# A change to a kernel

A Trainium2 kernel in Tile. Each change is traced through the code before it is run; then its result is given, and at the end why.

## The reference

~~~python
import numpy as np
import jax
import jax.numpy as jnp
def _softmax(x, axis=-1):
    return jax.nn.softmax(x, axis=axis)
def _gelu(x):
    return jax.nn.gelu(x, approximate=True)
def _silu(x):
    return jax.nn.silu(x)
def _sigmoid(x):
    return jax.nn.sigmoid(x)
def _layernorm(x, axis=-1, eps=1e-05):
    m = jnp.mean(x, axis=axis, keepdims=True)
    v = jnp.var(x, axis=axis, keepdims=True)
    return (x - m) / jnp.sqrt(v + eps)
def _scatter_add(tgt, idx, src, axis=0):
    return tgt.at[idx].add(src)
def _segment_sum(src, seg, n):
    return jax.ops.segment_sum(src, seg, n)
kernel_name = 'mk_flamingo_gated_d1_seqx_r8_866368'
def setup_inputs(seed: int=0):
    np.random.seed(seed)
    _w = jnp.asarray
    def _rec_inputs():
        import jax
        import jax.numpy as jnp
        _rk = jax.random.key(seed)
        x = -0.0002928 + 1 * jax.random.normal(jax.random.fold_in(_rk, 1), (8, 256, 128), jnp.float32)
        _lenS = 256 - jax.random.randint(jax.random.fold_in(_rk, 7), (8,), 0, max(1, 256 // 4) + 1, jnp.int32)
        _lenS2 = 1601 - jax.random.randint(jax.random.fold_in(_rk, 8), (8,), 0, max(1, 1601 // 4) + 1, jnp.int32)
        _ctx_1024P = jax.random.normal(jax.random.fold_in(_rk, 11), (8, 16, 128), jnp.float32)
        _ctx_1024c = jax.random.dirichlet(jax.random.fold_in(_rk, 511), 0.3 * jnp.ones((16,), jnp.float32), (8, 1601))
        _ctx_1024t = jnp.einsum('bsk,bkd->bsd', _ctx_1024c, _ctx_1024P)
        _ctx_1024t = _ctx_1024t * jax.lax.rsqrt(jnp.mean(jnp.square(_ctx_1024t)) + 1e-12) * 0.953939
        ctx_1024 = -1.39393e-06 + 0.999914 * (_ctx_1024t + 0.3 * jax.random.normal(jax.random.fold_in(_rk, 611), (8, 1601, 128), jnp.float32))
        _validS = jnp.arange(256)[None, :] < _lenS[:, None]
        _validS2 = jnp.arange(1601)[None, :] < _lenS2[:, None]
        _causal = jnp.tril(jnp.ones((256, 256), dtype=bool))
        mask_BxS2_bf0 = jnp.logical_not(jnp.ones((8, 1601), dtype=bool))
        _g = jax.random.normal(jax.random.fold_in(_rk, 9001), (2, 1), jnp.float32)
        _g = jnp.sign(_g) * jnp.maximum(jnp.abs(_g), 1.0) + (_g == 0) * 1.0
        g_xattn = _g[0]
        g_ffn = _g[1]
        return (x, ctx_1024, mask_BxS2_bf0, g_xattn, g_ffn)
    x, ctx_1024, mask_BxS2_bf0, g_xattn, g_ffn = _rec_inputs()
    def _L0_xattn_setup():
        import jax, jax.numpy as jnp
        import numpy as np
        B, S, D = (2, 256, 128)
        H, DK, DV = (16, 64, 64)
        NEG_INF = -1e+30
        key = jax.random.key(seed)
        ks = jax.random.split(key, 12)
        s = 0.02
        return {'queries': jax.random.normal(ks[0], (B, S, D), jnp.float32), 'keys': jax.random.normal(ks[1], (B, S, D), jnp.float32), 'values': jax.random.normal(ks[2], (B, S, D), jnp.float32), 'mask': jnp.zeros((B, S), dtype=bool), 'Wq': jax.random.normal(ks[3], (D, H * DK), jnp.float32) * s, 'bq': jnp.zeros((H * DK,), jnp.float32), 'Wk': jax.random.normal(ks[4], (D, H * DK), jnp.float32) * s, 'bk': jnp.zeros((H * DK,), jnp.float32), 'Wv': jax.random.normal(ks[5], (D, H * DV), jnp.float32) * s, 'bv': jnp.zeros((H * DV,), jnp.float32), 'Wo': jax.random.normal(ks[6], (H * DV, D), jnp.float32) * s, 'bo': jnp.zeros((D,), jnp.float32)}
    _L0_xattn_all = _L0_xattn_setup()
    _L0_xattn_in = {k: v for k, v in _L0_xattn_all.items() if k in ('Wq', 'bq', 'Wk', 'bk', 'Wv', 'bv', 'Wo', 'bo')}
    del _L0_xattn_all
    def _L0_ffn_setup():
        import jax, jax.numpy as jnp
        import numpy as np
        E, D, H = (8, 128, 512)
        B, S = (4, 512)
        TEMPERATURE = 1.0
        key = jax.random.key(seed)
        ks = jax.random.split(key, 7)
        sc = 0.02
        return {'x': jax.random.normal(ks[0], (B, S, D), dtype=jnp.float32), 'W1': jax.random.normal(ks[1], (E, D, H), dtype=jnp.float32) * sc, 'b1': jax.random.normal(ks[2], (E, H), dtype=jnp.float32) * sc, 'W2': jax.random.normal(ks[3], (E, H, D), dtype=jnp.float32) * sc, 'b2': jax.random.normal(ks[4], (E, D), dtype=jnp.float32) * sc, 'Wr': jax.random.normal(ks[5], (D, E), dtype=jnp.float32) * sc, 'br': jax.random.normal(ks[6], (E,), dtype=jnp.float32) * sc}
    _L0_ffn_all = _L0_ffn_setup()
    _L0_ffn_in = {k: v for k, v in _L0_ffn_all.items() if k in ('W1', 'b1', 'W2', 'b2', 'Wr', 'br')}
    del _L0_ffn_all
    return {'x': x, 'ctx_1024': ctx_1024, 'mask_BxS2_bf0': mask_BxS2_bf0, 'g_xattn': g_xattn, 'g_ffn': g_ffn, 'L0_xattn_Wq': _L0_xattn_in['Wq'], 'L0_xattn_bq': _L0_xattn_in['bq'], 'L0_xattn_Wk': _L0_xattn_in['Wk'], 'L0_xattn_bk': _L0_xattn_in['bk'], 'L0_xattn_Wv': _L0_xattn_in['Wv'], 'L0_xattn_bv': _L0_xattn_in['bv'], 'L0_xattn_Wo': _L0_xattn_in['Wo'], 'L0_xattn_bo': _L0_xattn_in['bo'], 'L0_ffn_W1': _L0_ffn_in['W1'], 'L0_ffn_b1': _L0_ffn_in['b1'], 'L0_ffn_W2': _L0_ffn_in['W2'], 'L0_ffn_b2': _L0_ffn_in['b2'], 'L0_ffn_Wr': _L0_ffn_in['Wr'], 'L0_ffn_br': _L0_ffn_in['br']}
def reference(x, ctx_1024, mask_BxS2_bf0, g_xattn, g_ffn, L0_xattn_Wq, L0_xattn_bq, L0_xattn_Wk, L0_xattn_bk, L0_xattn_Wv, L0_xattn_bv, L0_xattn_Wo, L0_xattn_bo, L0_ffn_W1, L0_ffn_b1, L0_ffn_W2, L0_ffn_b2, L0_ffn_Wr, L0_ffn_br):
    import jax
    import jax.numpy as jnp
    def _L0_xattn_ref(queries, keys, values, mask, Wq, bq, Wk, bk, Wv, bv, Wo, bo):
        import jax, jax.numpy as jnp
        import numpy as np
        B, S, D = (2, 256, 128)
        H, DK, DV = (16, 64, 64)
        NEG_INF = -1e+30
        b, sq, _ = queries.shape
        sk = keys.shape[1]
        q = (queries @ Wq + bq).reshape(b, sq, H, DK).transpose(0, 2, 1, 3)
        k = (keys @ Wk + bk).reshape(b, sk, H, DK).transpose(0, 2, 1, 3)
        v = (values @ Wv + bv).reshape(b, sk, H, DV).transpose(0, 2, 1, 3)
        scores = jnp.einsum('bhqd,bhkd->bhqk', q, k) / jnp.sqrt(jnp.float32(DK))
        scores = jnp.where(mask[:, None, None, :], NEG_INF, scores)
        causal = jnp.triu(jnp.ones((sq, sk), dtype=bool), k=1)
        scores = jnp.where(causal[None, None], NEG_INF, scores)
        attn = jax.nn.softmax(scores, axis=-1)
        out = jnp.einsum('bhqk,bhkd->bhqd', attn, v)
        out = out.transpose(0, 2, 1, 3).reshape(b, sq, H * DV)
        return out @ Wo + bo
    def _L0_ffn_ref(x, W1, b1, W2, b2, Wr, br):
        import jax, jax.numpy as jnp
        import numpy as np
        E, D, H = (8, 128, 512)
        B, S = (4, 512)
        TEMPERATURE = 1.0
        routing_logits = (x @ Wr + br) / TEMPERATURE
        routing_probs = jax.nn.softmax(routing_logits, axis=-1)
        indices = jnp.argmax(routing_probs, axis=-1)
        out = jnp.zeros_like(x)
        num_experts = W1.shape[0]
        for i in range(num_experts):
            mask = (indices == i).astype(x.dtype)[..., None]
            xi = x * mask
            h = jax.nn.relu(xi @ W1[i] + b1[i])
            out = out + (h @ W2[i] + b2[i])
        return out
    x = x + jnp.tanh(g_xattn[0]) * _L0_xattn_ref(_layernorm(x, axis=-1), ctx_1024, ctx_1024, mask_BxS2_bf0, L0_xattn_Wq, L0_xattn_bq, L0_xattn_Wk, L0_xattn_bk, L0_xattn_Wv, L0_xattn_bv, L0_xattn_Wo, L0_xattn_bo)
    x = x + jnp.tanh(g_ffn[0]) * _L0_ffn_ref(_layernorm(x, axis=-1), L0_ffn_W1, L0_ffn_b1, L0_ffn_W2, L0_ffn_b2, L0_ffn_Wr, L0_ffn_br)
    return x
_drawn_inputs = setup_inputs
def setup_inputs(seed=0):
    import zlib
    import numpy as np
    out = dict(_drawn_inputs(seed))
    spreads = {'L0_xattn_bq': (0.0, 0.8),
     'L0_xattn_bk': (0.0, 0.8),
     'L0_xattn_bv': (0.0, 0.1),
     'L0_xattn_bo': (0.0, 0.1)}
    factors = {'L0_xattn_Wq': 8.0, 'L0_xattn_Wk': 8.0, 'L0_ffn_b1': 3.915, 'L0_ffn_br': 2.689}
    for name, (base, spread) in spreads.items():
        noise = np.random.default_rng([zlib.crc32(name.encode()), seed]).standard_normal(out[name].shape)
        drawn = base * np.exp(spread * noise) if base else spread * noise
        out[name] = jnp.asarray(drawn.astype(out[name].dtype))
    for name, factor in factors.items():
        out[name] = (out[name] * factor).astype(out[name].dtype)
    return out
~~~

## The kernel

This version passes the check below.

~~~python
from contextlib import ExitStack
import concourse.bass as bass
import concourse.tile as tile
from concourse import mybir
from concourse.masks import make_identity
from concourse._compat import with_exitstack
F32 = mybir.dt.float32
BF16 = mybir.dt.bfloat16
U8 = mybir.dt.uint8
I32 = mybir.dt.int32
AF = mybir.ActivationFunctionType
ALU = mybir.AluOpType
AX = mybir.AxisListType
PSUM = bass.MemoryType.PSUM
P = 128
B, S, D = 8, 256, 128
SK = 1601
H, DK = 16, 64
E, FF = 8, 512
NPAIR = B // 2
NC = H // 2
NHC = FF // P
EPS = 1e-5
NEG = -1e30
NEG_ALL = -1e29
N = B * S
NT = N // P
NDYN = NT - 1
ROW = 264
WROW = 1156
AT_C, AT_B1 = FF, FF + D
U0, K0, K1, U1, SW = 1, 2, 130, 386, 387
@with_exitstack
def tile_gated_xattn_moe(
    ctx: ExitStack,
    tc: tile.TileContext,
    x, cx, mask, g_x, g_f, wq, bq, wk, bk, wv, bv, wo, bo, w1, b1, w2, b2, wr, br, out,
):
    nc = tc.nc
    const = ctx.enter_context(tc.tile_pool(name="const", bufs=1))
    p1 = ctx.enter_context(tc.tile_pool(name="p1", bufs=1))
    p2 = ctx.enter_context(tc.tile_pool(name="p2", bufs=2))
    p4 = ctx.enter_context(tc.tile_pool(name="p4", bufs=4))
    p5 = ctx.enter_context(tc.tile_pool(name="p5", bufs=5))
    ps_s = ctx.enter_context(tc.tile_pool(name="ps_s", bufs=2, space=PSUM))
    ps_t = ctx.enter_context(tc.tile_pool(name="ps_t", bufs=2, space=PSUM))
    ps_m = ctx.enter_context(tc.tile_pool(name="ps_m", bufs=2, space=PSUM))
    dram = ctx.enter_context(tc.tile_pool(name="dram", bufs=1, space=bass.MemoryType.DRAM))
    def misc(name):
        return ps_m.tile([P, 512], F32, tag="misc", name=name)
    def free_order(ins, key):
        tc.declare_no_dep(ins.ins, group=key, reason="rows of their own")
        tc.add_to_no_dep_group(key, ins.ins)
    x_sb = [const.tile([P, 4, D], F32, name=f"x_{p}") for p in range(NPAIR)]
    c_sb = [const.tile([P, 4, D], F32, name=f"c_{p}") for p in range(NPAIR)]
    def load_x(eng, p):
        eng.dma_start(
            out=x_sb[p].rearrange("p (b t) d -> p b t d", b=2),
            in_=x[2 * p : 2 * p + 2].rearrange("b (t p) d -> p b t d", p=P),
        )
    def load_c(eng, p):
        for b in range(2):
            eng.dma_start(
                out=c_sb[p][:, 2 * b : 2 * b + 2], in_=cx[2 * p + b, 0:S, :].rearrange("(t p) d -> p t d", p=P)
            )
    wq_sb = const.tile([P, H * DK], F32, name="wq_sb")
    wk_sb = const.tile([P, H * DK], F32, name="wk_sb")
    wv_sb = const.tile([P, H * DK], F32, name="wv_sb")
    wo_sb = const.tile([P, NC, D], F32, name="wo_sb")
    ws = const.tile([P, E, WROW], F32, name="ws")
    wr_sb = const.tile([P, E], F32, name="wr_sb")
    bo_sb = const.tile([P, D], F32, name="bo_sb")
    br4 = const.tile([1, 4 * E], F32, name="br4")
    g_sb = const.tile([P, 2], F32, name="g_sb")
    mask_sb = const.tile([P, B, S], U8, name="mask_sb")
    NB = 3 * NC + E * NHC
    brow = const.tile([NB, P], F32, name="brow")
    b2_sb = const.tile([E, D], F32, name="b2_sb")
    load_x(nc.sync, 0)
    load_c(nc.scalar, 0)
    for i, b_ in enumerate((bq, bk, bv)):
        nc.scalar.dma_start(out=brow[i * NC : (i + 1) * NC, :], in_=b_.rearrange("(c p) -> c p", p=P))
    nc.scalar.dma_start(out=brow[24:56, :], in_=b1.rearrange("e (c p) -> (e c) p", p=P))
    nc.sync.dma_start(out=wq_sb, in_=wq)
    nc.sync.dma_start(out=wk_sb, in_=wk)
    nc.sync.dma_start(out=mask_sb, in_=mask[:, 0:S].partition_broadcast(P))
    nc.sync.dma_start(out=wv_sb, in_=wv)
    rows = const.tile([P, NT, ROW], F32, name="rows")
    ident = const.tile([P, P], F32, name="ident")
    make_identity(nc, ident)
    mhalf = const.tile([P, 4], F32, name="mhalf")
    nc.vector.memset(mhalf, -0.5)
    warm = const.tile([P, 4], F32, name="warm")
    nc.scalar.activation(warm, mhalf, AF.Exp)
    ksum = rows[:, NT - B : NT, 0 : 2 * D]
    TAIL = SK % S
    def keys_at(lo):
        return cx[:, lo : lo + S, :].rearrange("b (p k) d -> p b (k d)", k=2)
    def add_keys(i):
        if i < SK // S - 1:
            nc.gpsimd.dma_start(out=ksum, in_=keys_at(i * S), accum_op=ALU.add)
        else:
            nc.gpsimd.dma_start(
                out=ksum[0:TAIL, :, 0:D], in_=cx[:, SK - TAIL : SK, :].rearrange("b p d -> p b d"), accum_op=ALU.add
            )
    load_x(nc.sync, 1)
    load_c(nc.sync, 1)
    nc.sync.dma_start(out=ksum, in_=keys_at(SK - TAIL - S))
    nc.sync.dma_start(out=wo_sb, in_=wo.rearrange("(c p) d -> p c d", p=P))
    nc.sync.dma_start(out=g_sb[:, 0:1], in_=g_x.partition_broadcast(P))
    nc.sync.dma_start(out=g_sb[:, 1:2], in_=g_f.partition_broadcast(P))
    for t in range(4):
        nc.sync.dma_start(out=br4[:, t * E : (t + 1) * E], in_=br.rearrange("(o e) -> o e", o=1))
    nc.sync.dma_start(out=bo_sb, in_=bo.partition_broadcast(P))
    nc.sync.dma_start(out=wr_sb, in_=wr)
    nc.sync.dma_start(out=b2_sb, in_=b2)
    for p in range(2, NPAIR):
        load_x(nc.sync, p)
        load_c(nc.sync, p)
    nc.sync.dma_start(out=ws[:, :, 0:FF], in_=w1.rearrange("e d f -> d e f"))
    for e in range(E):
        nc.sync.dma_start(
            out=ws[:, e, FF : 2 * FF].rearrange("p (c d) -> p c d", d=D),
            in_=w2[e].rearrange("(c p) d -> p c d", p=P),
        )
    causal = const.tile([P, SW], F32, name="causal")
    nc.gpsimd.memset(causal, 0.0)
    for at in (K0, K1 + P):
        nc.gpsimd.affine_select(
            out=causal[:, at : at + P],
            in_=causal[:, at : at + P],
            compare_op=ALU.is_ge,
            fill=NEG,
            base=0,
            pattern=[[-1, P]],
            channel_multiplier=1,
        )
    ident_bf = const.tile([P, P], BF16, name="ident_bf")
    bT = const.tile([P, NB], F32, name="bT")
    bqT = const.tile([P, NC], F32, name="bqT")
    rb1 = const.tile([P, E * NHC], F32, name="rb1")
    tg = const.tile([P, 2], F32, name="tg")
    bias = const.tile([P, B, SW], BF16, name="bias")
    def bias_vectors():
        bt_ps = misc("bt_ps")
        nc.tensor.transpose(bt_ps[:, 0:NB], brow, ident[0:NB, 0:NB])
        nc.vector.tensor_copy(bT, bt_ps[:, 0:NB])
        nc.vector.tensor_scalar(bqT, bT[:, 0:NC], 0.125, None, ALU.mult)
    def plain_constants():
        nc.vector.memset(ones, 1.0)
        for e in range(E):
            nc.vector.memset(rank[:, e : e + 1], float(E - e))
        nc.vector.memset(ones_bf, 1.0)
        nc.vector.memset(upto, 0.0)
        for e in range(E):
            nc.vector.memset(upto[:, e, 0 : e + 1], 1.0)
        nc.vector.memset(rows[:, :, 2 * D + 1 : ROW], 0.0)
        nc.vector.tensor_copy(ident_bf, ident)
        nc.vector.memset(bias[:, :, 0:1], 0.0)
        nc.vector.memset(bias[:, :, U0 : U0 + 1], NEG_ALL)
        nc.vector.memset(bias[:, :, U1 : U1 + 1], NEG_ALL)
    def mask_bias(p):
        for at, n in ((K0, P), (K1, S)):
            nc.vector.scalar_tensor_tensor(
                out=bias[:, 2 * p : 2 * p + 2, at : at + n],
                in0=mask_sb[:, 2 * p : 2 * p + 2, 0:n],
                scalar=NEG,
                in1=causal[:, at : at + n].unsqueeze(1).to_broadcast([P, 2, n]),
                op0=ALU.mult,
                op1=ALU.add,
            )
    def gates():
        nc.scalar.activation(tg, g_sb, AF.Tanh)
    def scaled_bo():
        nc.vector.tensor_scalar(bo_sb, bo_sb, tg[:, 0:1], None, ALU.mult)
    def more_constants():
        nc.vector.tensor_copy(
            ws[:, :, FF + AT_B1 : FF + AT_B1 + NHC],
            bT[:, 3 * NC : 3 * NC + E * NHC].rearrange("p (e c) -> p e c", c=NHC),
        )
        nc.vector.tensor_scalar(rb1, bT[:, 3 * NC : 3 * NC + E * NHC], 0.0, None, ALU.max)
    ones = const.tile([P, P], F32, name="ones")
    rank = const.tile([P, E], F32, name="rank")
    ones_bf = const.tile([P, P], BF16, name="ones_bf")
    before = const.tile([P, P], BF16, name="before")
    def counted(name, shape, pattern, base=0, mult=0):
        i = const.tile([P, *shape], I32, name=f"{name}_i")
        f = const.tile([P, *shape], F32, name=name)
        made.append((i, f, pattern, base, mult))
        return i, f
    made = []
    _, lane = counted("lane", [1], [[0, 1]], 0, 1)
    _, first = counted("first", [E], [[N, E]])
    _, fills = counted("fills", [E, NDYN], [[0, E], [P, NDYN]], P)
    _, num_i = counted("num_i", [NDYN, E], [[1, NDYN], [0, E]])
    _, num_e = counted("num_e", [NDYN, E], [[0, NDYN], [1, E]])
    token_i, _ = counted("token", [NT], [[P, NT]], 0, 1)
    upto = const.tile([P, E, E], F32, name="upto")
    to_i = const.tile([P, E + NDYN], I32, name="to_i")
    blank = const.tile([P, 2 * ROW], F32, name="blank")
    def routing_constants():
        nc.gpsimd.memset(blank, 0.0)
        nc.gpsimd.memset(before, 1.0)
        nc.gpsimd.affine_select(
            out=before, in_=before, compare_op=ALU.is_gt, fill=0.0, base=0, pattern=[[1, P]], channel_multiplier=-1
        )
        for i, f, pattern, base, mult in made:
            nc.gpsimd.iota(i, pattern=pattern, base=base, channel_multiplier=mult)
            nc.vector.tensor_copy(f, i)
        nc.vector.tensor_copy(rows[:, :, 2 * D : 2 * D + 1].bitcast(I32), token_i.unsqueeze(2))
        nc.gpsimd.memset(to_i, 2 * N)
    cb = [const.tile([P, E], F32, name=f"cb_{p}") for p in range(NPAIR)]
    store = dram.tile([E * N, ROW], F32, name="store")
    out_rows = out.rearrange("b s d -> (b s) d")
    by_part = store.rearrange("(p g r) c -> p g (r c)", p=P, r=2)
    NFILL = 16
    def fill(i):
        n = E * N // (2 * P) // NFILL
        nc.sync.dma_start(out=by_part[:, n * i : n * (i + 1)], in_=blank.unsqueeze(1).to_broadcast([P, n, 2 * ROW]))
    def other(e):
        part = ws[:, e, FF + AT_C : FF + AT_C + D]
        pr = p1.tile([P, NHC, D], F32, tag="rest", name=f"pr_{e}")
        w = ws[:, e, FF : 2 * FF].rearrange("p (c d) -> p c d", d=D)
        r = rb1[:, e * NHC : (e + 1) * NHC].unsqueeze(2).to_broadcast([P, NHC, D])
        nc.gpsimd.tensor_tensor(pr, w, r, ALU.mult)
        nc.gpsimd.tensor_tensor(pr[:, 0:2], pr[:, 0:2], pr[:, 2:4], ALU.add)
        nc.gpsimd.tensor_tensor(part, pr[:, 0], pr[:, 1], ALU.add)
    def others():
        part = ws[:, :, FF + AT_C : FF + AT_C + D]
        zero = p1.tile([P, E, D], F32, tag="rest", name="zero")
        for h in range(2):
            ps = misc(f"zero_{h}")
            nc.tensor.matmul(ps, lhsT=ones, rhs=part[:, 4 * h : 4 * h + 4], start=True, stop=True)
            nc.vector.tensor_copy(zero[:, 4 * h : 4 * h + 4].rearrange("p e d -> p (e d)"), ps)
        yield
        all_ps = misc("all_ps")
        nc.tensor.matmul(all_ps[:, 0:D], lhsT=ones[0:E, :], rhs=b2_sb, start=True, stop=True)
        total = const.tile([P, D], F32, name="total")
        nc.vector.tensor_reduce(total, zero.rearrange("p e d -> p d e"), AX.X, ALU.add)
        nc.vector.tensor_tensor(total, all_ps[:, 0:D], total, ALU.add)
        yield
        for e in range(0, E, 2):
            z = zero[:, e : e + 2]
            nc.gpsimd.tensor_tensor(z, total.unsqueeze(1).to_broadcast([P, 2, D]), z, ALU.subtract)
            nc.gpsimd.tensor_scalar(part[:, e : e + 2], z, tg[:, 1:2], None, ALU.mult)
            yield
    z0 = const.tile([B, D], F32, name="z0")
    z_rows = dram.tile([B, D], F32, name="z_rows")
    zb = const.tile([P, B, D], F32, name="zb")
    def mean_value():
        cm_ps = misc("cm_ps")
        for b in range(B):
            for k in range(2):
                nc.tensor.matmul(
                    cm_ps[:, b : b + 1], lhsT=ksum[:, b, k * D : (k + 1) * D], rhs=ones[:, 0:1],
                    start=(k == 0), stop=(k == 1),
                )
        cm = const.tile([P, B], F32, name="cm")
        nc.vector.tensor_scalar(cm, cm_ps[:, 0:B], 1.0 / SK, None, ALU.mult)
        yield
        vm_ps = misc("vm_ps")
        for c in range(NC):
            nc.tensor.matmul(
                vm_ps[:, c * B : (c + 1) * B], lhsT=wv_sb[:, c * P : (c + 1) * P], rhs=cm, start=True, stop=True
            )
        vm = const.tile([P, NC, B], F32, name="vm")
        nc.vector.tensor_copy(vm.rearrange("p c b -> p (c b)"), vm_ps[:, 0 : NC * B])
        yield
        z_ps = misc("z_ps")
        for c in range(NC):
            nc.tensor.matmul(z_ps[0:B, 0:D], lhsT=vm[:, c], rhs=wo_sb[:, c], start=(c == 0), stop=(c == NC - 1))
        nc.vector.tensor_scalar(z0, z_ps[0:B, 0:D], tg[0:B, 0:1], None, ALU.mult)
        nc.sync.dma_start(out=z_rows, in_=z0)
        nc.sync.dma_start(out=zb, in_=z_rows.partition_broadcast(P))
        yield
    ln = {}
    def ln_stats(key, src, t):
        if t == 0:
            st = p2.tile([P, 4, 6], F32, tag="ln_st", name=f"st_{key}")
            mv = p2.tile([P, 4, 2], F32, tag="ln_mv", name=f"mv_{key}")
            ln[key] = st, mv
        st, mv = ln[key][:2]
        nc.vector.bn_stats(st[:, t], src[:, t])
        nc.vector.bn_aggr(mv[:, t], st[:, t])
        if t == 3:
            ve = p2.tile([P, 4], F32, tag="ln_ve", name=f"ve_{key}")
            nc.gpsimd.tensor_scalar(ve, mv[:, :, 1], EPS, None, ALU.add)
            rstd = p2.tile([P, 4], F32, tag="ln_rs", name=f"rs_{key}")
            nc.gpsimd.tensor_tensor(rstd, ve, mhalf, ALU.pow)
            shift = p2.tile([P, 4], F32, tag="ln_sh", name=f"sh_{key}")
            nc.gpsimd.tensor_scalar(shift, mv[:, :, 0], -1.0, None, ALU.mult)
            nc.gpsimd.tensor_tensor(shift, shift, rstd, ALU.mult)
            ln[key] = shift, rstd
    def ln_apply(key, dst, src):
        shift, rstd = ln.pop(key)
        for t in range(4):
            nc.scalar.activation(
                dst[:, t], src[:, t], AF.Identity, bias=shift[:, t : t + 1], scale=rstd[:, t : t + 1]
            )
    def transposed(dst, src, name):
        ps = misc(f"tr_{name}")
        for t in range(4):
            nc.tensor.transpose(ps[:, t * P : (t + 1) * P], src[:, t], ident)
        nc.vector.tensor_copy(dst, ps)
    xT, cT, qT, kT, vS, attT, umask = {}, {}, {}, {}, {}, {}, {}
    xn = {}
    def prologue_c(p):
        cT[p] = p2.tile([P, 512], F32, tag="cT", name=f"cT_{p}")
        transposed(cT[p], c_sb[p], f"c{p}")
    def prologue_apply(p):
        xn[p] = p1.tile([P, 4, D], F32, tag="xn", name=f"xn_{p}")
        ln_apply(f"x{p}", xn[p], x_sb[p])
    def prologue_x(p):
        xT[p] = p2.tile([P, 512], F32, tag="xT", name=f"xT_{p}")
        transposed(xT[p], xn.pop(p), f"x{p}")
    def add_bo(p):
        nc.gpsimd.tensor_tensor(x_sb[p], x_sb[p], bo_sb.unsqueeze(1).to_broadcast([P, 4, D]), ALU.add)
    NG = NC * NPAIR
    def query(g):
        p, c = g // NC, g % NC
        ps = misc(f"q_{g}")
        nc.tensor.matmul(ps, lhsT=wq_sb[:, c * P : (c + 1) * P], rhs=xT[p], start=True, stop=True)
        qT[g] = p2.tile([P, 512], F32, tag="qT", name=f"qT_{g}")
        nc.scalar.activation(qT[g], ps, AF.Identity, bias=bqT[:, c : c + 1], scale=0.125)
    def key(g):
        p, c = g // NC, g % NC
        ps = misc(f"k_{g}")
        nc.tensor.matmul(ps, lhsT=wk_sb[:, c * P : (c + 1) * P], rhs=cT[p], start=True, stop=True)
        kT[g] = p2.tile([P, 512], F32, tag="kT", name=f"kT_{g}")
        nc.scalar.activation(kT[g], ps, AF.Identity, bias=bT[:, NC + c : NC + c + 1])
    def value(n):
        h, t = n // 4, n % 4
        if t == 0:
            vS[h] = p2.tile([P, 4, 512], F32, tag="v", name=f"v_{h}")
        p, c = h // 2, 4 * (h % 2)
        ps = misc(f"v_{n}")
        nc.tensor.matmul(
            ps, lhsT=cT[p][:, t * P : (t + 1) * P], rhs=wv_sb[:, c * P : c * P + 512], start=True, stop=True
        )
        nc.scalar.activation(vS[h][:, t], ps, AF.Identity)
    sc, prob, nmax, ssum, probT = {}, {}, {}, {}, {}
    def biases(g):
        for b in range(2):
            sc[g, b] = ps_s.tile([P, 2, 512], F32, tag="sc", name=f"sc_{g}_{b}")
            for j in range(2):
                nc.tensor.matmul(
                    sc[g, b][:, j, 0:SW], lhsT=ident_bf, rhs=bias[:, 2 * (g // NC) + b], start=True, stop=False
                )
    def scores(g, b):
        q, k, s = qT[g], kT[g], sc[g, b]
        for at, n, t in ((K0, P, 0), (K1, S, 1)):
            for j in range(2):
                r = slice(DK * j, DK * (j + 1))
                nc.tensor.matmul(
                    s[:, j, at : at + n],
                    lhsT=q[r, b * S + t * P : b * S + (t + 1) * P],
                    rhs=k[r, b * S : b * S + n],
                    start=False,
                    stop=(t == 1),
                )
        nmax[g, b] = p4.tile([P, 2, 2], F32, tag="nmax", name=f"nmax_{g}_{b}")
        for t, (lo, hi) in enumerate(((U0, K1), (K1, SW))):
            nc.vector.tensor_reduce(nmax[g, b][:, t], s[:, :, lo:hi], AX.X, ALU.max, negate=True)
    def exps(g, b):
        s, m = sc.pop((g, b)), nmax.pop((g, b))
        pr = p5.tile([P, 2, SW], F32, tag="prob", name=f"prob_{g}_{b}")
        sm = p4.tile([P, 2, 2], F32, tag="ssum", name=f"ssum_{g}_{b}")
        for t, (lo, hi) in enumerate(((U0, K1), (K1, SW))):
            for j in range(2):
                nc.scalar.activation(
                    pr[:, j, lo:hi],
                    s[:, j, lo:hi],
                    AF.Exp,
                    bias=m[:, t, j : j + 1],
                    accum_out=sm[:, t, j : j + 1],
                )
        prob[g, b], ssum[g, b] = pr, sm
    def normalized(g, b):
        pr = prob[g, b]
        rs = p4.tile([P, 2, 2], F32, tag="rs", name=f"rs_{g}_{b}")
        nc.vector.reciprocal(rs, ssum.pop((g, b)))
        if g % NC == 0:
            p = g // NC
            if b == 0:
                umask[p] = p2.tile([P, 4], F32, tag="um", name=f"um_{p}")
            nc.gpsimd.tensor_copy(umask[p][:, 2 * b : 2 * b + 1], pr[:, 0, U0 : U0 + 1])
            nc.gpsimd.tensor_copy(umask[p][:, 2 * b + 1 : 2 * b + 2], pr[:, 0, U1 : U1 + 1])
        for t, (lo, hi) in enumerate(((K0, K1), (K1, U1))):
            r = rs[:, t].unsqueeze(2).to_broadcast([P, 2, hi - lo])
            nc.gpsimd.tensor_tensor(pr[:, :, lo:hi], pr[:, :, lo:hi], r, ALU.mult)
    def turn(g, i):
        b, j = i // 2, i % 2
        pr = prob[g, b]
        ps = ps_t.tile([P, 512], F32, tag="pt", name=f"pt_{g}_{i}")
        for n in range(3):
            nc.tensor.transpose(ps[:, n * P : (n + 1) * P], pr[:, j, K0 + n * P : K0 + (n + 1) * P], ident)
        pt = p5.tile([P, 3 * P], F32, tag="probT", name=f"probT_{g}_{i}")
        nc.vector.tensor_copy(pt, ps[:, 0 : 3 * P])
        probT[g, i] = pt
        if j == 1:
            prob.pop((g, b))
    def values(g):
        p, c = g // NC, g % NC
        o = misc(f"o_{g}")
        v = vS[g // 4]
        for b in range(2):
            for n in range(2):
                for j in range(2):
                    cols = slice((c % 4) * P + DK * j, (c % 4) * P + DK * (j + 1))
                    lo = b * S + n * P
                    nc.tensor.matmul(
                        o[DK * j : DK * (j + 1), lo : (b + 1) * S],
                        lhsT=v[:, 2 * b + n, cols],
                        rhs=probT[g, 2 * b + j][:, 0:S] if n == 0 else probT[g, 2 * b + j][:, S : S + P],
                        start=(n == 0),
                        stop=(n == 1),
                    )
        for i in range(4):
            probT.pop((g, i))
        attT[g] = p1.tile([P, 512], F32, tag="attT", name=f"attT_{g}", bufs=NC + 4)
        nc.vector.tensor_scalar(attT[g], o, bT[:, 2 * NC + c : 2 * NC + c + 1], None, ALU.add)
    x2T = {}
    def residual(p):
        z = p1.tile([P, 4, D], F32, tag="rest", name=f"z_{p}")
        for b in range(2):
            nc.gpsimd.tensor_tensor(
                z[:, 2 * b : 2 * b + 2],
                zb[:, 2 * p + b : 2 * p + b + 1].to_broadcast([P, 2, D]),
                umask[p][:, 2 * b : 2 * b + 2].unsqueeze(2).to_broadcast([P, 2, D]),
                ALU.mult,
            )
        nc.gpsimd.tensor_tensor(x_sb[p], x_sb[p], z, ALU.add)
    y_ps = {}
    def attention_out(p, t):
        ps = y_ps[p, t] = misc(f"y_{p}_{t}")
        for c in range(NC):
            nc.tensor.matmul(
                ps[:, 0:D],
                lhsT=attT[p * NC + c][:, t * P : (t + 1) * P],
                rhs=wo_sb[:, c],
                start=(c == 0),
                stop=(c == NC - 1),
            )
    def evict_out(p, t):
        ps = y_ps.pop((p, t))
        nc.vector.scalar_tensor_tensor(
            rows[:, 4 * p + t, D : 2 * D], ps[:, 0:D], tg[:, 0:1], x_sb[p][:, t], ALU.mult, ALU.add
        )
    def norm2_stats(p, t):
        ln_stats(f"y{p}", rows[:, 4 * p : 4 * p + 4, D : 2 * D], t)
    def norm2_apply(p):
        ln_apply(f"y{p}", rows[:, 4 * p : 4 * p + 4, 0:D], rows[:, 4 * p : 4 * p + 4, D : 2 * D])
    def norm2_turn(p):
        x2T[p] = p2.tile([P, 512], F32, tag="x2T", name=f"x2T_{p}")
        transposed(x2T[p], rows[:, 4 * p : 4 * p + 4, 0:D], f"y{p}")
    hot_of = {}
    def router(p):
        ps = misc(f"lg_{p}")
        lg, eq = [ps[:, k * 4 * E : (k + 1) * 4 * E].rearrange("p (t e) -> p t e", e=E) for k in range(2)]
        nc.tensor.matmul(ps[:, 0 : 4 * E], lhsT=ones[0:1, :], rhs=br4[0:1], start=True, stop=False)
        for t in range(4):
            nc.tensor.matmul(
                lg[:, t], lhsT=x2T[p][:, t * P : (t + 1) * P], rhs=wr_sb, start=False, stop=(t == 3)
            )
        best = p2.tile([P, 2, 4], F32, tag="best", name=f"best_{p}")
        nc.vector.tensor_reduce(best[:, 0], lg, AX.X, ALU.max)
        nc.vector.tensor_tensor(eq, lg, best[:, 0].unsqueeze(2).to_broadcast([P, 4, E]), ALU.is_equal)
        nc.vector.tensor_tensor(eq, eq, rank.unsqueeze(1).to_broadcast([P, 4, E]), ALU.mult)
        nc.vector.tensor_reduce(best[:, 1], eq, AX.X, ALU.max)
        hot = hot_of[p] = p2.tile([P, 4, E], BF16, tag="hot", name=f"hot_{p}")
        nc.vector.tensor_tensor(hot, eq, best[:, 1].unsqueeze(2).to_broadcast([P, 4, E]), ALU.is_equal)
    def router_places(p):
        hot = hot_of[p]
        n_ps = misc(f"n_{p}")
        for t in range(4):
            at = n_ps[:, t * E : (t + 1) * E]
            nc.tensor.matmul(at, lhsT=before, rhs=hot[:, t], start=True, stop=(t == 0))
            for u in range(t):
                nc.tensor.matmul(at, lhsT=ones_bf, rhs=hot[:, u], start=False, stop=(u == t - 1))
        for u in range(4):
            nc.tensor.matmul(n_ps[:, 4 * E : 5 * E], lhsT=ones_bf, rhs=hot[:, u], start=(u == 0), stop=(u == 3))
        start = first if p == 0 else cb[p - 1]
        at = n_ps[:, 0 : 4 * E].rearrange("p (t e) -> p t e", e=E)
        nc.vector.tensor_tensor(at, at, start.unsqueeze(1).to_broadcast([P, 4, E]), ALU.add)
        nc.vector.tensor_tensor(cb[p], n_ps[:, 4 * E : 5 * E], start, ALU.add)
        nc.vector.tensor_tensor(at, at, hot, ALU.mult)
        places[p] = const.tile([P, 4], I32, name=f"posi_{p}")
        pos = n_ps[:, 5 * E : 5 * E + 4]
        nc.vector.tensor_reduce(pos, at, AX.X, ALU.add)
        nc.vector.tensor_copy(places[p], pos)
    places = {}
    def scatter(n):
        p, t = n // 4, n % 4
        ins = nc.gpsimd.indirect_dma_start(
            out=store,
            out_offset=bass.IndirectOffsetOnAxis(ap=places[p][:, t : t + 1], axis=0),
            in_=rows[:, n],
            in_offset=None,
            bounds_check=E * N - 1,
            oob_is_err=True,
        )
        free_order(ins, "store")
    valid, chunk_of, expert_of = {}, {}, {}
    def plan():
        n = const.tile([P, E], F32, name="n_of")
        nc.vector.tensor_tensor(n, cb[NPAIR - 1], first, ALU.subtract)
        ok = const.tile([P, E + NDYN], F32, name="ok")
        nc.vector.tensor_tensor(ok[:, 0:E], n, lane.to_broadcast([P, E]), ALU.is_gt)
        big = const.tile([P, E, NDYN], F32, name="big")
        nc.vector.tensor_tensor(big, n.unsqueeze(2).to_broadcast([P, E, NDYN]), fills, ALU.is_gt)
        m = const.tile([P, E], F32, name="m_of")
        nc.vector.tensor_reduce(m, big, AX.X, ALU.add)
        tri = const.tile([P, E, E], F32, name="tri")
        nc.vector.tensor_tensor(tri, upto, m.unsqueeze(1).to_broadcast([P, E, E]), ALU.mult)
        end = const.tile([P, E], F32, name="end_of")
        nc.vector.tensor_reduce(end, tri, AX.X, ALU.add)
        wide = const.tile([P, NDYN, E], F32, name="wide")
        nc.vector.tensor_tensor(wide, end.unsqueeze(1).to_broadcast([P, NDYN, E]), num_i, ALU.is_le)
        whose = const.tile([P, NDYN], F32, name="whose")
        nc.vector.tensor_reduce(whose, wide, AX.X, ALU.add)
        nc.vector.tensor_scalar(whose, whose, float(E - 1), None, ALU.min)
        nc.vector.tensor_tensor(wide, num_e, whose.unsqueeze(2).to_broadcast([P, NDYN, E]), ALU.is_equal)
        nc.vector.tensor_tensor(m, m, end, ALU.subtract)
        both = const.tile([P, NDYN, E], F32, name="both")
        nc.vector.tensor_tensor(both, wide, m.unsqueeze(1).to_broadcast([P, NDYN, E]), ALU.mult)
        k = const.tile([P, NDYN], F32, name="k_of")
        nc.vector.tensor_reduce(k, both, AX.X, ALU.add)
        nc.vector.scalar_tensor_tensor(k, k, 1.0, num_i[:, :, 0], ALU.add, ALU.add)
        nc.vector.tensor_tensor(wide, wide, n.unsqueeze(1).to_broadcast([P, NDYN, E]), ALU.mult)
        left = const.tile([P, NDYN], F32, name="left")
        nc.vector.tensor_reduce(left, wide, AX.X, ALU.add)
        nc.vector.scalar_tensor_tensor(left, k, -float(P), left, ALU.mult, ALU.add)
        nc.vector.tensor_tensor(ok[:, E:], left, lane.to_broadcast([P, NDYN]), ALU.is_gt)
        ok_i = const.tile([P, E + NDYN], I32, name="ok_i")
        nc.vector.tensor_copy(ok_i, ok)
        nc.vector.scalar_tensor_tensor(k, whose, float(NT), k, ALU.mult, ALU.add)
        to_load = const.tile([P, 2, NDYN], I32, name="to_load")
        nc.vector.tensor_copy(to_load[:, 0], k)
        nc.vector.tensor_copy(to_load[:, 1], whose)
        valid[0] = ok_i
        chunk_of[0] = to_load
    chunks = store.rearrange("(c p) r -> c p r", p=P)
    loaded, weights, xsT, hT = {}, {}, {}, {}
    NCH, AHEAD = E + NDYN, 5
    def fetch(i):
        r = p5.tile([P, ROW], F32, tag="probT", name=f"sorted_{i}")
        if i < E:
            nc.sync.dma_start(out=r, in_=chunks[i * NT])
            weights[i] = ws[:, i, 0:FF], ws[:, i, FF:WROW]
        else:
            j = i - E
            e = nc.sync.value_load(chunk_of[0][0:1, 1, j : j + 1], min_val=0, max_val=E - 1)
            w = p1.tile([P, FF], F32, tag="attT", name=f"wa_{i}", bufs=NC + 4)
            v = p5.tile([P, WROW - FF], F32, tag="prob", name=f"wb_{i}")
            nc.sync.dma_start(out=w, in_=ws[:, bass.ds(e, 1), 0:FF].rearrange("p o r -> p (o r)"))
            nc.sync.dma_start(out=v, in_=ws[:, bass.ds(e, 1), FF:WROW].rearrange("p o r -> p (o r)"))
            weights[i] = w, v
            c = nc.sync.value_load(chunk_of[0][0:1, 0, j : j + 1], min_val=0, max_val=E * NT - 1)
            nc.sync.dma_start(out=r, in_=chunks[bass.ds(c, 1)].rearrange("o p r -> (o p) r"))
        loaded[i] = r
    def first_layer(i):
        r, (w, v) = loaded[i], weights[i]
        nc.vector.copy_predicated(to_i[:, i : i + 1], valid[0][:, i : i + 1], r[:, 2 * D : 2 * D + 1].bitcast(I32))
        ps = misc(f"xs_{i}")
        nc.tensor.transpose(ps[:, 0:P], r[:, 0:D], ident)
        xsT = p2.tile([P, P], F32, tag="kT", name=f"xsT_{i}")
        nc.vector.tensor_copy(xsT, ps[:, 0:P])
        h_ps = ps_s.tile([P, 512], F32, tag="sc", name=f"hs_{i}")
        for c in range(NHC):
            nc.tensor.matmul(
                h_ps[:, c * P : (c + 1) * P], lhsT=w[:, c * P : (c + 1) * P], rhs=xsT, start=True, stop=True
            )
        h = p2.tile([P, NHC, P], F32, tag="qT", name=f"h_{i}")
        for c in range(NHC):
            nc.scalar.activation(
                h[:, c], h_ps[:, c * P : (c + 1) * P], AF.Relu, bias=v[:, AT_B1 + c : AT_B1 + c + 1]
            )
        hT[i] = h
        nc.gpsimd.tensor_tensor(r[:, D : 2 * D], r[:, D : 2 * D], v[:, AT_C : AT_C + D], ALU.add)
    def second_layer(i):
        r, (_, w), h = loaded.pop(i), weights.pop(i), hT.pop(i)
        ps = ps_t.tile([P, 512], F32, tag="pt", name=f"ys_{i}")
        for c in range(NHC):
            nc.tensor.matmul(
                ps[:, 0:D],
                lhsT=h[:, c],
                rhs=w[:, c * D : (c + 1) * D],
                start=(c == 0),
                stop=(c == NHC - 1),
            )
        o = p4.tile([P, D], F32, tag="o", name=f"o_{i}")
        nc.vector.scalar_tensor_tensor(o, ps[:, 0:D], tg[:, 1:2], r[:, D : 2 * D], ALU.mult, ALU.add)
        ins = nc.gpsimd.indirect_dma_start(
            out=out_rows,
            out_offset=bass.IndirectOffsetOnAxis(ap=to_i[:, i : i + 1], axis=0),
            in_=o,
            in_offset=None,
            bounds_check=N - 1,
            oob_is_err=False,
        )
        free_order(ins, "out")
    def experts():
        plan()
        for i in range(AHEAD):
            fetch(i)
        for i in range(NCH + 1):
            if i + AHEAD < NCH:
                fetch(i + AHEAD)
            if i < NCH:
                first_layer(i)
            if i >= 1:
                second_layer(i - 1)
    def beside_copies(p, c):
        f, n = p - 1, p + 1
        if n < NPAIR and c < 4:
            ln_stats(f"x{n}", x_sb[n], c)
    def beside_scores(p, c):
        f, n = p - 1, p + 1
        if f >= 0:
            if 2 <= c <= 5:
                attention_out(f, c - 2)
            if 3 <= c <= 5:
                norm2_stats(f, c - 3)
            if c == 7:
                norm2_turn(f)
        if n < NPAIR:
            if c == 3:
                prologue_c(n)
            if c == 5:
                prologue_x(n)
        if f >= 0:
            if 2 <= c <= 5:
                evict_out(f, c - 2)
            if c == 5:
                norm2_stats(f, 3)
        if f >= 1 and c == 0:
            router(f - 1)
        if f >= 1 and c == 1:
            router_places(f - 1)
    def beside_values(p, c):
        if p + 1 < NPAIR and c == 4:
            prologue_apply(p + 1)
        if p >= 1 and c == 6:
            norm2_apply(p - 1)
    with tc.manual_schedule():
        plain_constants()
        for t in range(4):
            ln_stats("x0", x_sb[0], t)
        bias_vectors()
        prologue_c(0)
        prologue_apply(0)
        prologue_x(0)
        query(0)
        key(0)
        mask_bias(0)
        value(0)
        value(1)
        routing_constants()
        more_constants()
        for p in range(1, NPAIR):
            mask_bias(p)
        mean, rest_of = mean_value(), others()
        for g in range(NG + 2):
            p, c = g // NC, g % NC
            old, new = g - 2 if g >= 2 else None, g + 1 if g + 1 < NG else None
            if g == 1:
                gates()
            if NC <= g < NC + NFILL:
                fill(g - NC)
            if p >= 1 and c == 2:
                residual(p - 1)
            if old is not None:
                turn(old, 0)
            if new is not None:
                query(new)
            if g == NC + 1:
                next(mean)
            if old is not None:
                turn(old, 1)
            if 1 <= g <= NG:
                exps(g - 1, 1)
            beside_copies(p, c)
            if new is not None:
                key(new)
            if old is not None:
                turn(old, 2)
            if 1 <= g <= NG:
                for b in range(2):
                    normalized(g - 1, b)
            if g + 2 < NG:
                value(g + 2)
            if g == NC + 1:
                next(mean)
            beside_values(p, c)
            if old is not None:
                turn(old, 3)
            if g == 2:
                scaled_bo()
            beside_scores(p, c)
            if g < NG:
                biases(g)
                scores(g, 0)
                exps(g, 0)
                scores(g, 1)
            if g == NC:
                next(mean)
            if old is not None:
                values(old)
            if g < SK // S:
                add_keys(g)
            if NC + 4 <= g < NC + 4 + E:
                other(g - NC - 4)
            if NC + 4 + E <= g < NC + 10 + E:
                next(rest_of)
            if p < NPAIR and c == 3:
                add_bo(p)
            if NG - 8 <= g < NG:
                scatter(g - (NG - 8))
            if g == NG:
                residual(NPAIR - 1)
    p = NPAIR - 1
    for t in range(4):
        attention_out(p, t)
        evict_out(p, t)
        norm2_stats(p, t)
    norm2_apply(p)
    norm2_turn(p)
    router(p)
    router_places(p)
    for n in range(8, NT):
        scatter(n)
    experts()
_INS = [
    "x", "ctx_1024", "mask_BxS2_bf0", "g_xattn", "g_ffn",
    "L0_xattn_Wq", "L0_xattn_bq", "L0_xattn_Wk", "L0_xattn_bk", "L0_xattn_Wv", "L0_xattn_bv",
    "L0_xattn_Wo", "L0_xattn_bo",
    "L0_ffn_W1", "L0_ffn_b1", "L0_ffn_W2", "L0_ffn_b2", "L0_ffn_Wr", "L0_ffn_br",
]
_OUTS = [((B, S, D), "float32")]
def kernel(**inputs):
    import numpy as _np
    import concourse.bacc as _bacc
    import concourse.tile as _tile
    from concourse import mybir as _mybir
    from concourse.bass_utils import run_bass_kernel_spmd as _run
    nc = _bacc.Bacc("TRN2", target_bir_lowering=False, num_devices=1)
    arrays, args = {}, []
    for name in _INS:
        a = _np.ascontiguousarray(inputs[name])
        arrays[f"in_{name}_dram"] = a
        args.append(nc.dram_tensor(f"in_{name}_dram", a.shape, _mybir.dt.from_np(a.dtype), kind="ExternalInput").ap())
    for i, (shape, dtype) in enumerate(_OUTS):
        dt = _mybir.dt.from_np(_np.dtype(dtype))
        args.append(nc.dram_tensor(f"out_{i}_dram", shape, dt, kind="ExternalOutput").ap())
    with _tile.TileContext(nc) as tc:
        tile_gated_xattn_moe(tc, *args)
    r = _run(nc, [arrays], core_ids=[0])
    got = tuple(r.results[0][f"out_{i}_dram"] for i in range(len(_OUTS)))
    return got[0]
~~~

## The check

Each version is built for the chip and then run in the instruction-level simulator with its race detector on. The run must end, and the outputs must be finite and agree with the reference within bounds. A version can fail by a data race, a semaphore race, a deadlock, NaN or inf, wrong values, a read of memory that it has not written, or a refusal by the build. The simulator fills memory that was never written with NaN and refuses most reads of bytes that still belong to an earlier tile. Tile gives a tile its slot at its first write; tiles of one tag take their slots in the order in which the code first writes them, while other ready work may be reordered; a deadlock over slots is found when the kernel is built. The race detector takes semaphore waits and drains, with what follows from them, as order. Queue order serves between TensorE's matmuls and transposes, except in the row-tile case below; on another engine it does not order a compute instruction's write after an earlier compute instruction's read, whatever the distance. It also counts as data races, when nothing orders them, two engines on one PSUM bank and 32-partition quadrant, reads included; two matmuls from different row tiles of one tiling mode into one bank and quadrant; and two Pool instructions in which different Q7 cores both read or both write the same 16 partitions, the cores being counted from each operand's start partition. A wait on an engine's compute instruction covers its earlier compute instructions. Most reads of SBUF or PSUM bytes last written under another tensor's name are refused, padding included.

## Change 1, to the kernel above

~~~diff
--- before.py
+++ after.py
@@ -189,17 +189,18 @@
         made.append((i, f, pattern, base, mult))
         return i, f
     made = []
-    _, lane = counted("lane", [1], [[0, 1]], 0, 1)
     _, first = counted("first", [E], [[N, E]])
     _, fills = counted("fills", [E, NDYN], [[0, E], [P, NDYN]], P)
     _, num_i = counted("num_i", [NDYN, E], [[1, NDYN], [0, E]])
     _, num_e = counted("num_e", [NDYN, E], [[0, NDYN], [1, E]])
     token_i, _ = counted("token", [NT], [[P, NT]], 0, 1)
     upto = const.tile([P, E, E], F32, name="upto")
-    to_i = const.tile([P, E + NDYN], I32, name="to_i")
     blank = const.tile([P, 2 * ROW], F32, name="blank")
     def routing_constants():
         nc.gpsimd.memset(blank, 0.0)
+        for r in range(2):
+            at = r * ROW + 2 * D
+            nc.gpsimd.memset(blank[:, at : at + 1].bitcast(I32), 2 * N)
         nc.gpsimd.memset(before, 1.0)
         nc.gpsimd.affine_select(
             out=before, in_=before, compare_op=ALU.is_gt, fill=0.0, base=0, pattern=[[1, P]], channel_multiplier=-1
@@ -208,7 +209,6 @@
             nc.gpsimd.iota(i, pattern=pattern, base=base, channel_multiplier=mult)
             nc.vector.tensor_copy(f, i)
         nc.vector.tensor_copy(rows[:, :, 2 * D : 2 * D + 1].bitcast(I32), token_i.unsqueeze(2))
-        nc.gpsimd.memset(to_i, 2 * N)
     cb = [const.tile([P, E], F32, name=f"cb_{p}") for p in range(NPAIR)]
     store = dram.tile([E * N, ROW], F32, name="store")
     out_rows = out.rearrange("b s d -> (b s) d")
@@ -315,6 +315,8 @@
         transposed(xT[p], xn.pop(p), f"x{p}")
     def add_bo(p):
         nc.gpsimd.tensor_tensor(x_sb[p], x_sb[p], bo_sb.unsqueeze(1).to_broadcast([P, 4, D]), ALU.add)
+    NATT = NC + 1
+    att = const.tile([P, NATT * 512], F32, name="att")
     NG = NC * NPAIR
     def query(g):
         p, c = g // NC, g % NC
@@ -417,7 +419,7 @@
                     )
         for i in range(4):
             probT.pop((g, i))
-        attT[g] = p1.tile([P, 512], F32, tag="attT", name=f"attT_{g}", bufs=NC + 4)
+        attT[g] = att[:, g % NATT * 512 : (g % NATT + 1) * 512]
         nc.vector.tensor_scalar(attT[g], o, bT[:, 2 * NC + c : 2 * NC + c + 1], None, ALU.add)
     x2T = {}
     def residual(p):
@@ -500,12 +502,13 @@
             oob_is_err=True,
         )
         free_order(ins, "store")
-    valid, chunk_of, expert_of = {}, {}, {}
+    chunk_of = {}
+    later = dram.tile([E, P, WROW], F32, name="later")
+    def keep_weights():
+        nc.sync.dma_start(out=later.rearrange("e p r -> p e r"), in_=ws)
     def plan():
         n = const.tile([P, E], F32, name="n_of")
         nc.vector.tensor_tensor(n, cb[NPAIR - 1], first, ALU.subtract)
-        ok = const.tile([P, E + NDYN], F32, name="ok")
-        nc.vector.tensor_tensor(ok[:, 0:E], n, lane.to_broadcast([P, E]), ALU.is_gt)
         big = const.tile([P, E, NDYN], F32, name="big")
         nc.vector.tensor_tensor(big, n.unsqueeze(2).to_broadcast([P, E, NDYN]), fills, ALU.is_gt)
         m = const.tile([P, E], F32, name="m_of")
@@ -521,46 +524,32 @@
         nc.vector.tensor_scalar(whose, whose, float(E - 1), None, ALU.min)
         nc.vector.tensor_tensor(wide, num_e, whose.unsqueeze(2).to_broadcast([P, NDYN, E]), ALU.is_equal)
         nc.vector.tensor_tensor(m, m, end, ALU.subtract)
-        both = const.tile([P, NDYN, E], F32, name="both")
-        nc.vector.tensor_tensor(both, wide, m.unsqueeze(1).to_broadcast([P, NDYN, E]), ALU.mult)
+        nc.vector.tensor_tensor(wide, wide, m.unsqueeze(1).to_broadcast([P, NDYN, E]), ALU.mult)
         k = const.tile([P, NDYN], F32, name="k_of")
-        nc.vector.tensor_reduce(k, both, AX.X, ALU.add)
+        nc.vector.tensor_reduce(k, wide, AX.X, ALU.add)
         nc.vector.scalar_tensor_tensor(k, k, 1.0, num_i[:, :, 0], ALU.add, ALU.add)
-        nc.vector.tensor_tensor(wide, wide, n.unsqueeze(1).to_broadcast([P, NDYN, E]), ALU.mult)
-        left = const.tile([P, NDYN], F32, name="left")
-        nc.vector.tensor_reduce(left, wide, AX.X, ALU.add)
-        nc.vector.scalar_tensor_tensor(left, k, -float(P), left, ALU.mult, ALU.add)
-        nc.vector.tensor_tensor(ok[:, E:], left, lane.to_broadcast([P, NDYN]), ALU.is_gt)
-        ok_i = const.tile([P, E + NDYN], I32, name="ok_i")
-        nc.vector.tensor_copy(ok_i, ok)
         nc.vector.scalar_tensor_tensor(k, whose, float(NT), k, ALU.mult, ALU.add)
-        to_load = const.tile([P, 2, NDYN], I32, name="to_load")
-        nc.vector.tensor_copy(to_load[:, 0], k)
-        nc.vector.tensor_copy(to_load[:, 1], whose)
-        valid[0] = ok_i
+        to_load = const.tile([P, NDYN], I32, name="to_load")
+        nc.vector.tensor_copy(to_load, k)
         chunk_of[0] = to_load
     chunks = store.rearrange("(c p) r -> c p r", p=P)
     loaded, weights, xsT, hT = {}, {}, {}, {}
-    NCH, AHEAD = E + NDYN, 5
+    NCH, AHEAD = E + NDYN, 8
     def fetch(i):
-        r = p5.tile([P, ROW], F32, tag="probT", name=f"sorted_{i}")
+        r = loaded[i] = rows[:, i % NT]
         if i < E:
             nc.sync.dma_start(out=r, in_=chunks[i * NT])
-            weights[i] = ws[:, i, 0:FF], ws[:, i, FF:WROW]
+            w = ws[:, i]
         else:
             j = i - E
-            e = nc.sync.value_load(chunk_of[0][0:1, 1, j : j + 1], min_val=0, max_val=E - 1)
-            w = p1.tile([P, FF], F32, tag="attT", name=f"wa_{i}", bufs=NC + 4)
-            v = p5.tile([P, WROW - FF], F32, tag="prob", name=f"wb_{i}")
-            nc.sync.dma_start(out=w, in_=ws[:, bass.ds(e, 1), 0:FF].rearrange("p o r -> p (o r)"))
-            nc.sync.dma_start(out=v, in_=ws[:, bass.ds(e, 1), FF:WROW].rearrange("p o r -> p (o r)"))
-            weights[i] = w, v
-            c = nc.sync.value_load(chunk_of[0][0:1, 0, j : j + 1], min_val=0, max_val=E * NT - 1)
+            c = nc.sync.value_load(chunk_of[0][0:1, j : j + 1], min_val=0, max_val=E * NT - 1)
             nc.sync.dma_start(out=r, in_=chunks[bass.ds(c, 1)].rearrange("o p r -> (o p) r"))
-        loaded[i] = r
+            at = j % (NATT * 512 // WROW) * WROW
+            w = p1.tile([P, WROW], F32, tag='wtest', name=f'wt_{i}', bufs=1)
+            nc.sync.dma_start(out=w, in_=later[bass.ds(c // NT, 1)].rearrange("o p r -> (o p) r"))
+        weights[i] = w[:, 0:FF], w[:, FF:WROW]
     def first_layer(i):
         r, (w, v) = loaded[i], weights[i]
-        nc.vector.copy_predicated(to_i[:, i : i + 1], valid[0][:, i : i + 1], r[:, 2 * D : 2 * D + 1].bitcast(I32))
         ps = misc(f"xs_{i}")
         nc.tensor.transpose(ps[:, 0:P], r[:, 0:D], ident)
         xsT = p2.tile([P, P], F32, tag="kT", name=f"xsT_{i}")
@@ -592,7 +581,7 @@
         nc.vector.scalar_tensor_tensor(o, ps[:, 0:D], tg[:, 1:2], r[:, D : 2 * D], ALU.mult, ALU.add)
         ins = nc.gpsimd.indirect_dma_start(
             out=out_rows,
-            out_offset=bass.IndirectOffsetOnAxis(ap=to_i[:, i : i + 1], axis=0),
+            out_offset=bass.IndirectOffsetOnAxis(ap=r[:, 2 * D : 2 * D + 1].bitcast(I32), axis=0),
             in_=o,
             in_offset=None,
             bounds_check=N - 1,
@@ -712,6 +701,8 @@
                 other(g - NC - 4)
             if NC + 4 + E <= g < NC + 10 + E:
                 next(rest_of)
+            if g == NC + 11 + E:
+                keep_weights()
             if p < NPAIR and c == 3:
                 add_bo(p)
             if NG - 8 <= g < NG:
~~~

### Trace

1. The diff, hunk by hunk.
   - Constants: `lane` and `to_i` go. `blank` gets int32 4096 (`2 * N`) in columns 256 and 520.
   - `att` is a new const tile, [128, 9*512] F32, with `NATT = NC + 1` = 9.
   - `attT[g]` becomes a slice of `att` at slot `g % 9`. Before, it was a pooled tile with `bufs=NC + 4` = 12.
   - `later` is a DRAM copy of `ws`, filled by `keep_weights()` at g = 27.
   - `plan()` drops `ok`, `left`, `both`, and reuses `wide`. `to_load` becomes [128, 15].
   - `fetch` loads into `rows[:, i % 16]`. Dynamic weights come from `later` into tag `wtest`, `bufs=1`. `AHEAD` goes from 5 to 8.
   - `first_layer` loses `copy_predicated`. The output scatter takes its offsets from column 256 of `r`.

2. Space. The `attT` tag gave 12*2048 = 24576 bytes per partition and is gone. `att` is 9*2048 = 18432 and `wtest` is 1156*4 = 4624, together 23056. Several small const tiles go too. The `prob` tag keeps its maximum of 2*387*4 = 3096 and `probT` its 1536. The SBUF total falls, so space closes.

3. Do blank rows carry a valid marker? `by_part` views two rows of 264 per group, so row r's token column is r*264 + 256: 256 and 520, as the loop `at = r * ROW + 2 * D` gives. `memset(blank, 0.0)` precedes on the same Pool engine with the same bytes, and Tile tracks that pair. Fill: n = 16384/256/16 = 4 groups, 16 calls, 64 groups, all of `store`. With `bounds_check=N - 1` and `oob_is_err=False`, 4096 is dropped. Real rows carry `token_i`. Closed.

4. Can a surplus dynamic chunk hit another expert's rows, now that `ok` is gone? For i past the last used chunk, `whose` is clamped to 7 and k = i + 1 + m[7] - end[7]. Since end[7] - m[7] >= 0 and i <= 14, k <= 15. If i >= end[7] then k >= m[7] + 1, which is past expert 7's filled chunks, where only blanks lie. The index 7*16 + k stays at or below 127. In `plan`, `wide` is overwritten by its product with m only after `whose` has been used; nothing needs it later. Closed.

5. `keep_weights` at g = 27: `others()` has yields 1 + 1 + 4 = 6, taken at g = 20 to 25, so `part` is final in code order. `ws[:, :, 0:1024]` comes from the loads, 1024:1152 from `other` and `others`, and 1152:1156 from `more_constants`. All 1156 columns are written before the copy. Closed.

6. Does `rows` serve as the fetch buffer? `fetch(0)` to `fetch(15)` write slots 0 to 15 after the scatters that read those slots; the same fetches read `store`, which the scatters wrote. `fetch(16)` is traced at i = 8 and overwrites slot 0, whose last reader is `second_layer(0)`, traced at i = 1, its offset read included. `fetch(22)` at i = 14 reuses slot 6, last read at i = 7. The tile name stays `rows`. Closed.

7. Can `wtest` with one buffer deadlock? `fetch(8)` is traced at i = 0 and `fetch(9)` at i = 1, while `wt_8` is read last in `second_layer(8)`, traced at i = 9. So `wt_9`'s load waits for `second_layer(8)`. That needs `rows` slot 8 and `wt_8`, both loaded in `fetch(8)`, ahead on the sync queue, plus the `kT`, `sc`, `qT`, `pt`, `o` slots, which rotate in order of i. Nothing `second_layer(8)` needs comes from `fetch(9)` or later. The experts stand outside `manual_schedule`. The loads are serialized but no cycle forms. `at` is computed and unused. Closed as slow only.

8. The `att` ring: is a slot rewritten while `attention_out` still needs it? With g = 8(f+1) + c, `beside_scores` runs `attention_out(f, c - 2)` for c = 2 to 5. Each call reads all eight of `attT[p * NC + c]`, that is 8f to 8f+7, at columns `t * P : (t + 1) * P`. Later in the same trip `values(old)` writes `attT[g - 2]`, which is 8f + 6 + c.
   - f = 0, g = 10 (c = 2): t = 0 reads attT[0..7] in slots 0 to 7; then attT[8] goes to slot 8. Sound.
   - g = 11 (c = 3): t = 1 reads slots 0 to 7; then attT[9] goes to slot 9 % 9 = 0, all 512 columns.
   - g = 12 (c = 4): t = 2 reads slot 0 as attT[0], but it now holds attT[9]. Then attT[10] goes to slot 1.
   - g = 13 (c = 5): t = 3 reads slots 0 and 1, which hold attT[9] and attT[10].
   Last read against newest write, the live set at c = 5 is 8f to 8f+10, eleven entries; nine slots do not hold it. The former 12 did.

9. Could dependency tracking rescue this? The slices belong to one const tile, so no slot release holds `values(9)` back until the t = 3 read. The read traced at g = 12 comes after the write traced at g = 11, so the order enforced is a read of the new data. There is no unordered pair and no NaN: each byte was written under the name `att`. The outcome is the same on every schedule.

10. Middle and last trips. f = 1: slots of attT[8] = 8 and attT[9] = 0. At g = 19, attT[17] goes to slot 8, and t = 2 at g = 20 reads it as attT[8]. f = 2: at g = 27, attT[25] goes to slot 7, which held attT[16], and t = 2 reads it at g = 28. For f = 3 the reads come after the loop, where attT[24..31] occupy eight distinct slots and nothing is written later. So batches 1, 3 and 5 get wrong attention output for all their rows (t = 2 and 3).

11. Size of the error. For t = 2 one head pair of eight, and for t = 3 two, come from another pair's batch and another head pair. Values have a spread near 0.02*sqrt(128) = 0.23, with `bv` 0.1 on top. Through 128 rows of `wo` at 0.02 the replaced part gives roughly 0.05 to 0.08 per output element, times a gate tanh of at least 0.76. The residual carries it to `out`, and some tokens' argmax expert may flip. Three of eight batches are affected, far beyond rounding in a mostly F32 kernel.

12. Weighing. Filling, routing, weight copy and single-buffered loads close in steps 3 to 7. The fault of steps 8 to 10 is certain, ordered and finite: it builds, ends, and gives wrong rows. The forecast is a mismatch with the reference, from `NATT = NC + 1` against reads that span four trips.

Verdict before the run: it gives wrong values (chance of passing: 4 in 100).

### Result

The version gave wrong values.

~~~text
output 0 (8, 256, 128): relative error 4.211e-02 (under 2e-2 is asked for); farthest at (5, 156, 41): -0.7084212899208069 for -0.2650207281112671
~~~

## Trying a fix

Step 8 found this fault. The farthest element, (5, 156, 41), lies in batch 5, rows from 128: pair f = 2, t = 3. The live set is eleven entries, 8f to 8f+10, because `values(old)` follows the reads in its trip; `NATT` has to supply eleven slots.

~~~diff
--- before.py
+++ after.py
@@ -316,5 +316,5 @@
     def add_bo(p):
         nc.gpsimd.tensor_tensor(x_sb[p], x_sb[p], bo_sb.unsqueeze(1).to_broadcast([P, 4, D]), ALU.add)
-    NATT = NC + 1
+    NATT = NC + 3
     att = const.tile([P, NATT * 512], F32, name="att")
     NG = NC * NPAIR
~~~

With eleven slots, attT[8f+11] first takes the slot of attT[8f] at c = 5, after the t = 3 read in code order, and Tile orders that write behind it. `att` grows by 4096 bytes to 22528 per partition; the SBUF total comes to about 209600 of about 212800. `wtest` keeps its own slot, untouched by `NATT`. The remaining risk is space or a smaller value fault hidden so far; both look unlikely. Chance of passing: 90 in 100.

The patched version passed the check.

The run confirms that eleven slots cure the fault in the simulator; the patched version was not run on a chip. `att` grows by 4096 bytes per partition, and nothing else of the change is given up. The pass shows that SBUF sufficed. No other place needs mending: `at` is still computed from `NATT` and unused.

## Why change 1 failed

The rule comes from the code: a hand-indexed ring needs as many slots as there are entries from the oldest still to be read to the newest written. Before the change, the pooled tag with `bufs=NC + 4` held twelve and tied each slot to its tile's readers. A chip would compute the same wrong rows, since the instructions themselves read the wrong data.

The trace in hindsight. The forecast was right, and step 8 decided it; the patched version bears its count out. Step 10 recounts the later trips correctly. Step 11's size is an estimate per element, not a derivation; the first run confirms only that the whole output misses the bound. That run also ended without a slot deadlock, a race report or NaN, which agrees with steps 7 and 9 as far as a simulator run can. No second fault showed.

To carry over. When pooled tiles become a hand-indexed ring in one tile, count the entries from the oldest still to be read to the newest written at each late read; dependency tracking orders the overwrite but does not keep the old data.
